# A change to a kernel

A Trainium2 kernel in raw Bass. Each change is traced through the code before it is run; then its result is given, and at the end why.

## The inputs

From the reference program:

~~~python
kernel_name = 'mk_perceiver_d1_seqx_r4_1a2707'
~~~

The reference program's inputs, by name, type and shape:

~~~text
x: float32 [4, 256, 256]
ctx_768: float32 [4, 4096, 192]
L0_xattn_wq: float32 [256, 256]
L0_xattn_bq: float32 [256]
L0_xattn_wk: float32 [256, 192]
L0_xattn_bk: float32 [256]
L0_xattn_wv: float32 [256, 192]
L0_xattn_bv: float32 [256]
L0_xattn_wo: float32 [256, 256]
L0_xattn_bo: float32 [256]
L0_attn_w_qkv: float32 [256, 768]
L0_attn_b_qkv: float32 [768]
L0_attn_w_out: float32 [256, 256]
L0_attn_b_out: float32 [256]
L0_ffn_Wr: float32 [256, 16]
L0_ffn_br: float32 [16]
L0_ffn_W1: float32 [16, 256, 1024]
L0_ffn_b1: float32 [16, 1024]
L0_ffn_W2: float32 [16, 1024, 256]
L0_ffn_b2: float32 [16, 256]
~~~

## The kernel

This version passes the check below. Parts that the changes do not touch are left out, as marked.

~~~python
from contextlib import ExitStack
import numpy as np
import concourse.bass as bass
from concourse import mybir
F32 = mybir.dt.float32
BF16 = mybir.dt.bfloat16
U32 = mybir.dt.uint32
I32 = mybir.dt.int32
ACT = mybir.ActivationFunctionType
# ... lines 10 to 15 stand in the diff
TOK = BATCH * SEQ
TT = TOK // P
KE = EMB // P
KC = CTX // 2
GH = 4
GROUPS = BATCH * HEADS // GH
NG = HEADS // GH
KT = KV // P
CH = 512
NCH = KV // CH
VW = HD + 1
SLOTS = 6
K_PART = (0, 0, 0, 1, 1, 2)
Q_PART = (0, 1, 2, 0, 1, 0)
STK = SLOTS * HD
# ... lines 31 to 36 stand in the diff
HC = HID // P
SLOT_TILES = NSEL * TOK // P + BANKS - 1
class Counter:
    def __init__(self, sem):
        self.sem, self.value = sem, 0
def build(nc, a, out, scratch):
    ctx = ExitStack()
    with ctx:
        def counter(name):
            return Counter(ctx.enter_context(nc.semaphore(name)))
        queue = {n: [] for n in ("pe", "act", "dve", "pool", "sp")}
        waited = {n: {} for n in queue}
        every = []
        def put(engine, make, sem, after=(), by=1):
            waits = []
            for c, v in after:
                if waited[engine].get(c, 0) < v:
                    waited[engine][c] = v
                    waits.append((c.sem, v))
            if sem is not None:
                sem.value += by
                if sem not in every:
                    every.append(sem)
            queue[engine].append((waits, make, sem.sem if sem else None, by))
            return (sem, sem.value) if sem else None
        def dma(engine, dst, src, sem, after=()):
# ... lines 63 to 76 stand in the diff
                v = v.rearrange("p (a b) -> p a b", a=shape[0])
            elif len(shape) == 3:
# ... lines 79 to 84 stand in the diff
        identf = carve((P,))
        identb = carve((P,), BF16)
        lsel = carve((P,))
        stats = carve((TT, 6))
        mv = carve((TT, 2))
# ... lines 90 to 96 stand in the diff
        dve_ln = counter("dve_ln")
        pe_lnT = counter("pe_lnT")
        act_lnT = counter("act_lnT")
        act_ln = counter("act_ln")
        dma("sp", x, a["x"], ld_const)
# ... lines 102 to 108 stand in the diff
            for i in range(TT):
                t2 = put("dve", lambda e, i=i: e.bn_aggr(mv[:, i, :], stats[:, i, :]), dve_ln, [t])
            var = rtmp[:, 0, :]
            t = put("dve", lambda e: e.tensor_scalar_add(var, mv[:, :, 1], EPS), dve_ln, [t2])
            t = put("act", lambda e: e.activation(rstd, var, ACT.Ln), act_ln, [t])
            t = put("act", lambda e: e.activation(rstd, rstd, ACT.Exp, scale=-0.5), act_ln, [t])
            sq = rtmp[:, 1, :]
            for _ in range(2):
                t = put("dve", lambda e: e.tensor_tensor(sq, rstd, rstd, ALU.mult), dve_ln, [t])
# ... lines 118 to 128 stand in the diff
                    dst = bank(banks[n % 2])
# ... lines 130 to 149 stand in the diff
        wv = carve((2, EMB))
        wo = carve((NG, EMB))
        bk = carve((KE,))
        bv = carve((NG,))
        bq = carve((KE,))
        part_max = carve((GH * 2, NCH))
        neg_max = carve((GH * 2,))
        neg_rest = carve((GH * 2,))
        neg_parts = carve((3, GH * 2), BF16)
        keep_top, top[0] = top[0], setup_at
        xn1 = carve((TT, EMB))
        xT1 = carve((KE, TOK))
        wq = carve((KE, EMB))
        qf = carve((KE, TOK))
# ... lines 164 to 171 stand in the diff
        for dst, src in ((wk, "wkT"), (wv, "wvT")):
            dma("sp", dst[0:KC], a[src], ld_w)
# ... lines 174 to 228 stand in the diff
        exp_done = []
        pv_done = []
        max_used = [None, None]
        n_max = [0]
        pieces_read = [[]]
        pieces_ready = {}
        val_written = {}
# ... lines 236 to 257 stand in the diff
                    t = dma("sp", kstack[g % 3][s * HD:(s + 1) * HD, h], pieces[row:row + HD, K_PART[s]],
                            ld_k[g % 3], after)
            k_ready[g] = t
# ... lines 261 to 267 stand in the diff
                                                      start=(k == 0), stop=(k == 1)),
                        pe_proj, opt(t_in, t_w, x_free[0]))
            ctx_used[i] = t
            sl = slice(c * CH, (c + 1) * CH)
            hi = pieces[:, 0, sl]
            t_hi = put("act", lambda e: e.activation(hi, dst, ACT.Identity, bias=bk[:, m:m + 1]), act_hi,
                       [t] + pieces_read[0])
            r = rest[c % 2]
# ... lines 276 to 282 stand in the diff
            pieces_ready[mt] = [t_hi, t]
        rest_used = [None, None]
# ... lines 285 to 291 stand in the diff
                t = put("pe", lambda e, k=k: e.matmul(dst, ctx_in[i][0:KC, k, j * P:(j + 1) * P], wv[0:KC, k],
                                                      start=(k == 0), stop=(k == 1)),
                        pe_proj, opt(t_in, t_w, x_free[0]))
            if j == CH // P - 1:
                ctx_used[i] = t
            old = pv_done[(b * NG - 1) * KT + t_] if b else None
            x_free[0] = val_written[b, t_] = put("act", lambda e: e.activation(
                vals[:, t_].rearrange("p (h w) -> p h w", w=VW)[:, :, 0:HD],
                dst.rearrange("p (h w) -> p h w", w=HD), ACT.Copy), act_val, opt(t, old, t_vones))
        def max_task(g, n):
            hq, c = divmod(n, NCH)
            h, qt = divmod(hq, 2)
            i = n_max[0] % 2
            n_max[0] += 1
# ... lines 306 to 312 stand in the diff
            t = put("dve", lambda e: e.tensor_reduce(neg_max, part_max, AX_X, ALU.max, negate=True), dve_neg,
                    [max_used[0], max_used[1]])
            t = put("dve", lambda e: e.tensor_copy(neg_parts[:, 0], neg_max), dve_neg, [t, (pe_end, pe_end.value)])
            t = put("dve", lambda e: e.tensor_tensor(neg_rest, neg_max, neg_parts[:, 0], ALU.subtract), dve_neg, [t])
            t = put("dve", lambda e: e.tensor_copy(neg_parts[:, 1], neg_rest), dve_neg, [t])
            t = put("dve", lambda e: e.tensor_tensor(neg_parts[:, 2], neg_rest, neg_parts[:, 1], ALU.subtract),
                    dve_neg, [t])
            both = bank(M_BANKS[0], 2)
            for hq in range(GH * 2):
                t2 = put("pe", lambda e, hq=hq: e.matmul(both[STK:ROWS, hq * P:(hq + 1) * P], neg_parts[:, :, hq],
                                                         identb, start=True, stop=True),
                         pe_end, [t, max_used[0], max_used[1], t_identb])
            t = put("dve", lambda e: e.tensor_copy(qstack[g % 3][STK:ROWS].rearrange("p h t -> p (h t)"),
                                                   both[STK:ROWS]), dve_neg, [t2])
            max_used[0] = max_used[1] = neg_ready[g] = t
# ... lines 328 to 341 stand in the diff
            w = opt(exp_done[n], val_written[b, t_], o_read[0], t_vones)
            for j in range(GH):
# ... lines 344 to 366 stand in the diff
            for hg in range(NG):
                t = put("pe", lambda e, hg=hg: e.matmul(xb, o_norm[:, hg, qt * P:(qt + 1) * P], w[:, hg],
                                                        start=(hg == 0), stop=(hg == NG - 1)),
                        pe_out, opt(norm_done[NG - 1], x_free[0]))
            i = b * (SEQ // P) + qt
            x_free[0] = put("dve", lambda e: e.tensor_tensor(x[:, i], xb, x[:, i], ALU.add), dve_end, [t])
        def finish_tasks(g):
            b, hg = divmod(g, NG)
            todo = {1: lambda: end_norm(hg, bv)}
            if hg == NG - 1:
                todo[3] = lambda: out_project(b, 0, wo)
                todo[4] = lambda: out_project(b, 1, wo)
            return todo
        MAXES = GH * 2 * NCH
        for s in range(-2, GROUPS + 1):
# ... lines 382 to 410 stand in the diff
        top[0] = kept
        xn2 = carve((TT, EMB))
        xT2 = carve((KE, TOK))
        wqkv = carve((KE, 3 * EMB))
        wo2 = carve((NG, EMB))
        bqkv = carve((2 * KE,))
        bv2 = carve((NG,))
        bo2 = carve((EMB,))
        wmask = carve((2, WIN))
        hmask = carve((P // HD,))
        q2 = carve((KE, TOK))
# ... lines 422 to 430 stand in the diff
        for dst, src in ((wqkv, "w_qkv"), (wo2, "w_out"), (bqkv, "b_qk"), (bv2, "b_v"), (bo2, "b_out"),
# ... lines 432 to 440 stand in the diff
                       [t_wb, (dve_ln, dve_ln.value)])
        free = [None, None]
        n = 0
        for m in range(2 * KE):
            for half in range(2):
                dst = bank(2 + n % 2)
                for k in range(KE):
                    t = put("pe", lambda e, m=m, half=half, k=k, dst=dst: e.matmul(
                        dst, wqkv[:, k, m * P:(m + 1) * P], xT2[:, k, half * CH:(half + 1) * CH],
                        start=(k == 0), stop=(k == KE - 1)), pe_qkv, opt(t_xT, t_wb, free[n % 2]))
                to = (q2 if m < KE else k2)[:, m % KE, half * CH:(half + 1) * CH]
                sc = QSCALE if m < KE else 1.0
                free[n % 2] = put("dve", lambda e, m=m, dst=dst, to=to, sc=sc: e.tensor_scalar(
                    to, dst, bqkv[:, m:m + 1], sc, ALU.add, ALU.mult), dve_qkv, [t])
                n += 1
            if m < KE:
                for j in range(P // HD):
                    t_qm = put("dve", lambda e, m=m, j=j: e.tensor_scalar_mul(
                        qm[:, m * (P // HD) + j], q2[:, m], hmask[:, j:j + 1]), dve_qkv, [free[0], free[1]])
        for i in range(TT):
            dst = bank(2 + n % 2)[:, 0:EMB]
            for k in range(KE):
                t = put("pe", lambda e, i=i, k=k, dst=dst: e.matmul(
                    dst, xT2[:, k, i * P:(i + 1) * P], wqkv[:, k, 2 * EMB:3 * EMB],
                    start=(k == 0), stop=(k == KE - 1)), pe_qkv, opt(t_xT, t_wb, free[n % 2]))
            free[n % 2] = put("dve", lambda e, i=i, dst=dst: e.tensor_copy(
# ... lines 467 to 483 stand in the diff
            for j in range(GH):
                h = hg * GH + j
                t = put("pe", lambda e, j=j, h=h: e.matmul(
# ... lines 487 to 542 stand in the diff
        xT3 = carve((KE, TOK))
        wr = carve((KE, BANKS))
        br = carve((BANKS,))
        b2 = carve((EMB,))
        bank_no = carve((BANKS,))
        tile_size = carve((TT,))
        tile_no = carve((SLOT_TILES,))
        before = carve((P,))
# ... lines 551 to 561 left out
        both = padded[:, TT:]
# ... lines 563 to 566 left out
        tiles = carve((BANKS,))
# ... lines 568 to 572 left out
        past = carve((SLOT_TILES, BANKS))
        ownerf = carve((SLOT_TILES,))
        owner = carve((SLOT_TILES,), I32)
        RING = 5
        w1s = [carve((KE, HID)) for _ in range(RING)]
        w2s = [carve((HC, EMB)) for _ in range(RING)]
        b1s = [carve((HC,)) for _ in range(RING)]
        xin = [carve((EMB,)) for _ in range(RING)]
        xTt = [carve((KE, P)) for _ in range(2)]
        hid = [carve((HC, P)) for _ in range(2)]
        yout = [carve((EMB,)) for _ in range(3)]
        picked = [carve((EMB,)) for _ in range(4)]
        ld_c = counter("ld_c")
# ... lines 586 to 592 stand in the diff
            return v.rearrange("p (o e) -> p o e", o=1).broadcast_to([P, TT, BANKS])
        def over_banks(v):
            return v.rearrange("p (t o) -> p t o", o=1).broadcast_to([P, TT, BANKS])
        for i in range(TT):
            for k in range(KE):
                t = put("pe", lambda e, i=i, k=k: e.matmul(bank(2)[:, i * BANKS:(i + 1) * BANKS],
                                                           xT3[:, k, i * P:(i + 1) * P], wr[:, k],
                                                           start=(k == 0), stop=(k == KE - 1)), pe_r, [t_xT, t_wc])
        lgp = bank(2)[:, 0:TT * BANKS].rearrange("p (t e) -> p t e", t=TT)
        t = put("dve", lambda e: e.tensor_tensor(logit, lgp, over_tiles(br), ALU.add), dve_r, [t])
        t = put("dve", lambda e: e.reduce_max(lmax, logit, AX_X), dve_r, [t])
        t = put("dve", lambda e: e.tensor_tensor(logit, logit, over_banks(lmax), ALU.subtract), dve_r, [t])
        t = put("act", lambda e: e.activation(prob, logit, ACT.Exp), act_r, [t])
        t = put("dve", lambda e: e.reduce_sum(psumr, prob, AX_X), dve_r, [t])
        t = put("dve", lambda e: e.reciprocal(prec, psumr), dve_r, [t])
# ... lines 608 to 666 left out
        pe_x, act_x, pe_h, act_h, dve_h, pe_y, dve_y = (counter(n) for n in (
# ... lines 668 to 671 left out
        def load_tile(j):
            i = j % RING
# ... lines 674 to 678 left out
                    ld_w12[i].sem, 16)
                return e.dma_start(b1s[i], a["b1"][bass.ds(owns, 1)].rearrange("o p k -> p (o k)"))
            ld_w12[i].value += 32
            w_in[j] = put("sp", weights, ld_w12[i], opt(t_owner, down_pe.get(j - RING)), 16)
        def load_rows(j):
            x_in[j] = dma("act", xin[j % RING], scratch["slots_x"][j * P:(j + 1) * P], ld_x[j % RING],
                          opt(t_rows, turned.get(j - RING)))
# ... lines 686 to 693 stand in the diff
                           opt(t, up_pe.get(j - 2)))
        def up(j):
            for hb in range(2):
                dst = bank(2 * (j % 2) + hb)
                for q in range(HC // 2):
                    hc = hb * (HC // 2) + q
                    for k in range(KE):
                        t = put("pe", lambda e, k=k, q=q, hc=hc, dst=dst: e.matmul(
                            dst[:, q * P:(q + 1) * P], w1s[j % RING][:, k, hc * P:(hc + 1) * P], xTt[j % 2][:, k],
                            start=(k == 0), stop=(k == KE - 1)), pe_h,
                            opt(w_in[j], xT_in[j], *h_in.get(j - 2, ())))
                ws = opt(t, down_pe.get(j - 2))
                for q in range(HC // 2):
# ... lines 707 to 711 left out
                    else:
                        t_a = put("act", lambda e, hc=hc, src=src: e.activation(
# ... lines 714 to 742 left out
        for i in range(TT):
            t = put("pe", lambda e, i=i: e.matmul(bank(i // 4)[0:BANKS, (i % 4) * P:(i % 4 + 1) * P], gate[:, i],
                                                  identf, start=True, stop=True), pe_r,
# ... lines 746 to 782 left out
        def _(e):
            play("pe", e)
        @block.scalar
        def _(e):
            play("act", e)
        @block.vector
        def _(e):
            play("dve", e)
        @block.gpsimd
        def _(e):
            play("pool", e)
        @block.sync
        def _(e):
            play("sp", e)
def layouts(i):
    f = np.float32
    def rows(w, k, p=P):
# ... lines 800 to 840 left out
        "tile_size": spread(P * np.arange(TT, dtype=f)),
# ... lines 842 to 845 left out
def kernel(**inputs):
# ... lines 847 to 854 left out
    scratch = {"qparts": nc.dram_tensor("qparts", (3, EMB, TOK), BF16, kind="Internal").ap()}
    for name in ("slots_x", "slots_y"):
        scratch[name] = nc.dram_tensor(name, (SLOT_TILES * P, EMB), F32, kind="Internal").ap()
# ... lines 858 to 860 left out
~~~

## The check

Each version is built for the chip and then run in the instruction-level simulator with its race detector on. The run must end, and the outputs must be finite and agree with the reference within bounds. A version can fail by a data race, a semaphore race, a deadlock, NaN or inf, wrong values, a read of memory that it has not written, or a refusal by the build. The simulator fills memory that was never written with NaN and refuses most reads of bytes that still belong to an earlier tile.

## Change 1, to the kernel above

~~~diff
--- before.py
+++ after.py
@@ -10,6 +10,7 @@
 ALU = mybir.AluOpType
 AX_X = mybir.AxisListType.X
 P = 128
+WORDS = 53000
 BATCH, SEQ, EMB = 4, 256, 256
 KV, CTX = 4096, 192
 HEADS, HD = 16, 16
@@ -31,6 +32,7 @@
 ROWS = STK + 3
 QSCALE = 1.0 / HD ** 0.5
 EPS = 1e-5
+NW = 3
 HALF = 32
 WIN = P + HALF
 BANKS, HID, NSEL = 16, 1024, 2
@@ -63,14 +65,14 @@
             return put(engine, lambda e, d=dst, s=src: e.dma_start(d, s), sem, after, 16)
         def phase_end():
             return [(c, c.value) for c in every]
-        arena = ctx.enter_context(nc.sbuf_tensor("arena", [P, 52600], F32))
+        arena = ctx.enter_context(nc.sbuf_tensor("arena", [P, WORDS], F32))
         top = [0]
         def carve(shape, dt=F32):
             n = int(np.prod(shape)) * (2 if dt == BF16 else 4)
             n = (n + 3) // 4
             v = arena[:, top[0]:top[0] + n]
             top[0] += n
-            assert top[0] <= 52600, top[0]
+            assert top[0] <= WORDS, top[0]
             if dt != F32:
                 v = v.bitcast(dt)
             if len(shape) == 2:
@@ -79,6 +81,9 @@
                 v = v.rearrange("p (a b c) -> p a b c", a=shape[0], b=shape[1])
             return v
         psum = ctx.enter_context(nc.psum_tensor("psum", [P, 8 * 512], F32))
+        S_BANKS = (0, 2)
+        M_BANKS = (4, 5)
+        X_BANK, O_BANK = 6, 7
         def bank(i, n=1):
             return psum[:, i * 512:(i + n) * 512]
         x = carve((TT, EMB))
@@ -90,7 +95,6 @@
         rstd = carve((TT,))
         rtmp = carve((2, TT))
         o_raw = carve((SEQ,))
-        o_rl = carve((SEQ,))
         o_norm = carve((NG, SEQ))
         kept = top[0]
         ld_const = counter("ld_const")
@@ -102,7 +106,7 @@
         for dst, src in ((identf, "identf"), (lsel, "lsel")):
             t_const = dma("sp", dst, a[src], ld_const)
         t_identb = put("dve", lambda e: e.tensor_copy(identb, identf), dve_ln, [t_const])
-        def layernorm_T(xT, xn, after, banks):
+        def layernorm(xn, after):
             for i in range(TT):
                 put("dve", lambda e, i=i: e.bn_stats(stats[:, i, :], x[:, i, :]), dve_ln, after)
             t = (dve_ln, dve_ln.value)
@@ -118,11 +122,11 @@
                 t = put("dve", lambda e: e.tensor_tensor(sq, sq, var, ALU.mult), dve_ln, [t])
                 t = put("dve", lambda e: e.tensor_scalar(sq, sq, -0.5, 1.5, ALU.mult, ALU.add), dve_ln, [t])
                 t = put("dve", lambda e: e.tensor_tensor(rstd, rstd, sq, ALU.mult), dve_ln, [t])
-            norm = []
-            for i in range(TT):
-                norm.append(put("dve", lambda e, i=i: e.tensor_scalar(
-                    xn[:, i, :], x[:, i, :], mv[:, i, 0:1], rstd[:, i:i + 1], ALU.subtract, ALU.mult), dve_ln, [t]))
-            done, n = [], 0
+            return [put("dve", lambda e, i=i: e.tensor_scalar(
+                xn[:, i, :], x[:, i, :], mv[:, i, 0:1], rstd[:, i:i + 1], ALU.subtract, ALU.mult), dve_ln, [t])
+                for i in range(TT)]
+        def turn_rows(xT, xn, norm, banks):
+            n = 0
             evac = [None] * 2
             for k in range(KE):
                 for half in range(TT // 4):
@@ -130,20 +134,18 @@
                     for j in range(4):
                         i = 4 * half + j
                         w = [norm[i], t_const] + ([evac[n % 2]] if evac[n % 2] else [])
-                        t = put("pe", lambda e, i=i, j=j, k=k, dst=dst: e.matmul(
-                            dst[:, j * P:(j + 1) * P], xn[:, i, k * P:(k + 1) * P], identf, start=True, stop=True),
-                            pe_lnT, w)
+                        t = put("pe", lambda e, i=i, j=j, k=k, dst=dst: e.transpose(
+                            dst[:, j * P:(j + 1) * P], xn[:, i, k * P:(k + 1) * P], identf), pe_lnT, w)
                     evac[n % 2] = put("act", lambda e, k=k, half=half, dst=dst: e.activation(
                         xT[:, k, half * CH:(half + 1) * CH], dst, ACT.Copy), act_lnT, [t])
-                    done.append(evac[n % 2])
                     n += 1
-            return done[-1]
+            return evac[1]
         kstack = [carve((GH, KV), BF16) for _ in range(3)]
-        setup_at = top[0]
+        setup_at = top[0] - 2 * GH * KV // 2
         pieces = carve((3, KV), BF16)
         vals = carve((KT, HEADS * VW))
         ctx_in = [carve((2, CH)) for _ in range(2)]
-        wts = [carve((GH * SEQ,)) for _ in range(2)]
+        wts = [carve((GH * SEQ,)) for _ in range(NW)]
         qstack = [carve((GH, SEQ), BF16) for _ in range(3)]
         rest = [carve((CH,)) for _ in range(2)]
         wk = carve((2, EMB))
@@ -164,8 +166,7 @@
         bo_bc = carve((EMB,))
         qparts = carve((3, KE, TOK), BF16)
         qrest = carve((CH,))
-        blank = carve((EMB,))
-        assert top[0] <= keep_top
+        assert top[0] <= setup_at + 2 * GH * KV // 2
         top[0] = keep_top
         ld_w = counter("ld_w")
         dma("sp", wq, a["wqT"], ld_w)
@@ -174,55 +175,54 @@
         for dst, src in ((wo, "woT"), (bk, "bk"), (bv, "bv"), (bq, "bq"), (bo_bc, "bo")):
             t_w = dma("sp", dst, a[src], ld_w)
         pool_set = counter("pool_set")
-        for s in range(3):
-            t_ones = put("pool", lambda e, s=s: e.memset(kstack[s][STK:ROWS], 1.0), pool_set)
+        t_ones = [put("pool", lambda e: e.memset(kstack[0][STK:ROWS], 1.0), pool_set)]
+        t_vones = put("pool", lambda e: e.memset(vals.rearrange("p t (h w) -> p t h w", w=VW)[:, :, :, HD], 1.0),
+                      pool_set, t_ones)
         dve_set = counter("dve_set")
-        t_zero = put("dve", lambda e: e.memset(psum[:, :], 0.0), dve_set)
-        t_blank0 = put("pool", lambda e: e.memset(blank, 0.0), pool_set, [t_ones])
-        st_blank = counter("st_blank")
-        for j in range(SLOT_TILES):
-            t_blank = dma("sp", scratch["slots_x"][j * P:(j + 1) * P], blank, st_blank, [t_blank0])
-        t_xT = layernorm_T(xT1, xn1, [t_const, t_zero], (0, 1))
-        pe_q, dve_q, act_q, st_q = counter("pe_q"), counter("dve_q"), counter("act_q"), counter("st_q")
-        free = [None, None]
-        for m in range(KE):
-            for half in range(2):
-                n = 2 * m + half
-                dst = bank(2 + n % 2)
-                for k in range(KE):
-                    t = put("pe", lambda e, m=m, half=half, k=k, dst=dst: e.matmul(
-                        dst, wq[:, k, m * P:(m + 1) * P], xT1[:, k, half * CH:(half + 1) * CH],
-                        start=(k == 0), stop=(k == KE - 1)), pe_q, [t_xT, t_w] + [f for f in [free[n % 2]] if f])
-                sl = slice(half * CH, (half + 1) * CH)
-                free[n % 2] = t = put("dve", lambda e, m=m, sl=sl, dst=dst: e.tensor_scalar(
-                    qf[:, m, sl], dst, bq[:, m:m + 1], QSCALE, ALU.add, ALU.mult), dve_q, [t])
-                t = put("dve", lambda e, m=m, sl=sl: e.tensor_copy(qparts[:, 0, m, sl], qf[:, m, sl]), dve_q, [t])
-                t = put("dve", lambda e, m=m, sl=sl: e.tensor_tensor(
-                    qrest, qf[:, m, sl], qparts[:, 0, m, sl], ALU.subtract), dve_q, [t])
-                t = put("dve", lambda e, m=m, sl=sl: e.tensor_copy(qparts[:, 1, m, sl], qrest), dve_q, [t])
-                t = put("dve", lambda e, m=m, sl=sl: e.tensor_tensor(
-                    qparts[:, 2, m, sl], qrest, qparts[:, 1, m, sl], ALU.subtract), dve_q, [t])
-        qd = scratch["qparts"].rearrange("s (k p) t -> s p k t", p=P)
-        for s in range(3):
-            t_qd = dma("sp", qd[s], qparts[:, s], st_q, [t])
-        for i in range(TT):
-            t_bo = put("dve", lambda e, i=i: e.tensor_tensor(x[:, i, :], x[:, i, :], bo_bc, ALU.add), dve_q,
-                       [t_w, (dve_ln, dve_ln.value)])
-        setup_done = phase_end()
-        t_vones = put("pool", lambda e: e.memset(vals.rearrange("p t (h w) -> p t h w", w=VW)[:, :, :, HD], 1.0),
-                      pool_set, setup_done)
-        S_BANKS = (0, 2)
-        M_BANKS = (4, 5)
-        X_BANK, O_BANK = 6, 7
+        t_zero = put("dve", lambda e: e.memset(bank(O_BANK), 0.0), dve_set)
+        pe_q, dve_q, st_q = counter("pe_q"), counter("dve_q"), counter("st_q")
+        setup = {}
+        def normalise():
+            setup["rows"] = layernorm(xn1, [t_const])
+            for i in range(TT):
+                put("dve", lambda e, i=i: e.tensor_tensor(x[:, i, :], x[:, i, :], bo_bc, ALU.add), dve_q,
+                    [t_w, (dve_ln, dve_ln.value)])
+        def project_q():
+            t_xT = turn_rows(xT1, xn1, setup["rows"], (0, 1))
+            free, sub = [None, None], None
+            for m in range(KE):
+                for half in range(2):
+                    n = 2 * m + half
+                    dst = bank(2 + n % 2)
+                    for k in range(KE):
+                        t = put("pe", lambda e, m=m, half=half, k=k, dst=dst: e.matmul(
+                            dst, wq[:, k, m * P:(m + 1) * P], xT1[:, k, half * CH:(half + 1) * CH],
+                            start=(k == 0), stop=(k == KE - 1)), pe_q, [t_xT, t_w] + ([free[n % 2]] if n > 1 else []))
+                    sl = slice(half * CH, (half + 1) * CH)
+                    free[n % 2] = t = put("dve", lambda e, m=m, sl=sl, dst=dst: e.tensor_scalar(
+                        qf[:, m, sl], dst, bq[:, m:m + 1], QSCALE, ALU.add, ALU.mult), dve_q, [t])
+                    t = put("dve", lambda e, m=m, sl=sl: e.tensor_copy(qparts[:, 0, m, sl], qf[:, m, sl]), dve_q, [t])
+                    t = put("dve", lambda e, m=m, sl=sl: e.tensor_tensor(
+                        qrest, qf[:, m, sl], qparts[:, 0, m, sl], ALU.subtract), dve_q, [t] + ([sub] if sub else []))
+                    t = put("dve", lambda e, m=m, sl=sl: e.tensor_copy(qparts[:, 1, m, sl], qrest), dve_q, [t])
+                    sub = t = put("dve", lambda e, m=m, sl=sl: e.tensor_tensor(
+                        qparts[:, 2, m, sl], qrest, qparts[:, 1, m, sl], ALU.subtract), dve_q, [t])
+            qd = scratch["qparts"].rearrange("s (k p) t -> s p k t", p=P)
+            for s in range(3):
+                setup["q"] = dma("act", qd[s], qparts[:, s], st_q, [t])
+            setup["done"] = [setup["q"], (dve_q, dve_q.value), (pe_q, pe_q.value)]
+            for s in (1, 2):
+                t_ones.append(put("pool", lambda e, s=s: e.memset(kstack[s][STK:ROWS], 1.0), pool_set,
+                                  setup["done"] + [t_ones[-1], t_vones, (pool_part, pool_part.value)]))
         pe_proj, pe_score, pe_max, pe_pv, pe_end = (counter(n) for n in ("pe_proj", "pe_score", "pe_max", "pe_pv", "pe_end"))
         act_hi, act_exp, act_val = counter("act_hi"), counter("act_exp"), counter("act_val")
         dve_rest, dve_max, dve_end, dve_neg = (counter(n) for n in ("dve_rest", "dve_max", "dve_end", "dve_neg"))
         pool_part = counter("pool_part")
-        ld_ctx = [counter(f"ld_ctx{i}") for i in range(2)]
+        ld_ctx = [counter(f"ld_ctx{i}") for i in range(len(ctx_in))]
         ld_k = [counter(f"ld_k{i}") for i in range(3)]
         ld_q = [counter(f"ld_q{i}") for i in range(3)]
         x_free = [None]
-        ctx_used = [None, None]
+        ctx_used = [None] * len(ctx_in)
         n_ctx = [0]
         ctx_now = [None]
         scores_done = {}
@@ -236,22 +236,36 @@
         k_ready, q_ready, neg_ready = {}, {}, {}
         def opt(*t):
             return [v for v in t if v]
-        def load_ctx(b, c):
-            i = n_ctx[0] % 2
+        chunks = []
+        for s in range(-2, GROUPS):
+            if s % 2 == 0 and s + 2 < GROUPS:
+                chunks += [((s + 2) // NG, c) for c in range(NCH)]
+            if s % NG == NG - 1 and (s + 1) // NG < BATCH:
+                chunks += [((s + 1) // NG, c) for c in range(NCH)]
+        loaded = []
+        def load_ctx():
+            n = len(loaded)
+            if n < len(chunks):
+                b, c = chunks[n]
+                i = n % len(ctx_in)
+                loaded.append(dma("sp", ctx_in[i][0:KC], a["ctxT"][b, :, :, c * CH:(c + 1) * CH], ld_ctx[i],
+                                  opt(ctx_used[i])))
+        def next_ctx():
+            n = n_ctx[0]
             n_ctx[0] += 1
-            t = dma("sp", ctx_in[i][0:KC], a["ctxT"][b, :, :, c * CH:(c + 1) * CH], ld_ctx[i],
-                    opt(ctx_used[i]) + setup_done)
-            return i, t
+            load_ctx()
+            return n % len(ctx_in), loaded[n]
+        load_ctx()
         def load_q(g):
             b, hg = divmod(g, NG)
-            after = opt(scores_done.get(g - 3)) + setup_done + [t_qd]
+            after = opt(scores_done.get(g - 3)) + [setup["q"]]
             for s in range(SLOTS):
                 src = scratch["qparts"][Q_PART[s], hg * GH * HD:(hg + 1) * GH * HD, b * SEQ:(b + 1) * SEQ]
                 t = dma("sp", qstack[g % 3][s * HD:(s + 1) * HD], src.rearrange("(h d) t -> d h t", d=HD),
                         ld_q[g % 3], after)
             q_ready[g] = t
         def scatter_k(g):
-            after = opt(scores_done.get(g - 3), *pieces_ready[g // 2])
+            after = opt(scores_done.get(g - 3), *pieces_ready[g // 2]) + (setup["done"] if g else [])
             for h in range(GH):
                 row = ((g % 2) * GH + h) * HD
                 for s in range(SLOTS):
@@ -261,7 +275,7 @@
             pieces_read[0] = opt(*pieces_read[0]) + [t]
         def project_k(mt, c):
             b, m = divmod(mt, 2)
-            i, t_in = load_ctx(b, c)
+            i, t_in = next_ctx()
             dst = bank(X_BANK)
             for k in range(2):
                 t = put("pe", lambda e, k=k: e.matmul(dst, wk[0:KC, k, m * P:(m + 1) * P], ctx_in[i][0:KC, k],
@@ -276,7 +290,8 @@
             t_r = put("dve", lambda e: e.scalar_tensor_tensor(r, dst, bk[:, m:m + 1], hi, ALU.add, ALU.subtract),
                       dve_rest, opt(t_hi, rest_used[c % 2]))
             x_free[0] = t_r
-            t = put("pool", lambda e: e.tensor_copy(pieces[:, 1, sl], r), pool_part, [t_r] + pieces_read[0])
+            t = put("pool", lambda e: e.tensor_copy(pieces[:, 1, sl], r), pool_part,
+                    [t_r, (pool_set, pool_set.value)] + pieces_read[0])
             t = put("pool", lambda e: e.tensor_tensor(pieces[:, 2, sl], r, pieces[:, 1, sl], ALU.subtract),
                     pool_part, [t])
             rest_used[c % 2] = t
@@ -285,7 +300,7 @@
         def project_v(b, t_):
             c, j = divmod(t_, CH // P)
             if j == 0:
-                ctx_now[0] = load_ctx(b, c)
+                ctx_now[0] = next_ctx()
             i, t_in = ctx_now[0]
             dst = bank(X_BANK)[:, 0:EMB]
             for k in range(2):
@@ -306,7 +321,7 @@
             dst = bank(M_BANKS[i])
             t = put("pe", lambda e: e.matmul(dst, qstack[g % 3][0:STK, h, qt * P:(qt + 1) * P],
                                              kstack[g % 3][0:STK, h, c * CH:(c + 1) * CH], start=True, stop=True),
-                    pe_max, opt(k_ready[g], q_ready[g], max_used[i]) + setup_done)
+                    pe_max, opt(k_ready[g], q_ready[g], max_used[i]))
             max_used[i] = put("dve", lambda e: e.reduce_max(part_max[:, hq, c:c + 1], dst, AX_X), dve_max,
                               opt(t, (dve_neg, dve_neg.value)))
         def max_end(g):
@@ -328,14 +343,14 @@
         def scores(g, t_):
             n = g * KT + t_
             dst = bank(S_BANKS[n % 2], 2)
-            w = opt(k_ready[g], neg_ready[g], exp_done[n - 2] if n >= 2 else None, t_ones) + setup_done
+            w = opt(k_ready[g], neg_ready[g], exp_done[n - 2] if n >= 2 else None, t_ones[g % 3])
             for h in range(GH):
                 t = put("pe", lambda e, h=h: e.matmul(dst[:, h * SEQ:(h + 1) * SEQ],
                                                       kstack[g % 3][0:ROWS, h, t_ * P:(t_ + 1) * P],
                                                       qstack[g % 3][0:ROWS, h], start=True, stop=True), pe_score, w)
             scores_done[g] = t
-            exp_done.append(put("act", lambda e: e.activation(wts[n % 2], dst, ACT.Exp), act_exp,
-                                opt(t, pv_done[n - 2] if n >= 2 else None) + setup_done))
+            exp_done.append(put("act", lambda e: e.activation(wts[n % NW], dst, ACT.Exp), act_exp,
+                                opt(t, pv_done[n - NW] if n >= NW else None)))
         def weigh(g, t_):
             n = g * KT + t_
             b, hg = divmod(g, NG)
@@ -344,23 +359,23 @@
                 h = hg * GH + j
                 t = put("pe", lambda e, j=j, h=h: e.matmul(
                     bank(O_BANK)[32 * j:32 * j + VW, 0:SEQ], vals[:, t_, h * VW:(h + 1) * VW],
-                    wts[n % 2][:, j * SEQ:(j + 1) * SEQ], start=(t_ == 0), stop=(t_ == KT - 1)), pe_pv, w)
+                    wts[n % NW][:, j * SEQ:(j + 1) * SEQ], start=(t_ == 0), stop=(t_ == KT - 1)), pe_pv, w)
             pv_done.append(t)
         o_read = [t_zero]
         norm_done = {}
         def end_copy(last):
-            o_read[0] = put("dve", lambda e: e.tensor_copy(o_raw, bank(O_BANK)[:, 0:SEQ]), dve_end,
-                            opt(last, (pe_end, pe_end.value)))
+            o_read[0] = put("act", lambda e: e.activation(o_raw, bank(O_BANK)[:, 0:SEQ], ACT.Copy), act_end,
+                            opt(last, (pe_end, pe_end.value), (dve_end, dve_end.value)))
         def end_norm(hg, bias):
             xb = bank(X_BANK)[:, 0:SEQ]
             t = put("pe", lambda e: e.matmul(xb, lsel, o_raw, start=True, stop=True), pe_end,
                     opt(o_read[0], x_free[0]))
-            x_free[0] = t = put("dve", lambda e: e.reciprocal(o_rl, xb), dve_end, [t])
-            t = put("dve", lambda e: e.tensor_tensor(o_norm[:, hg], o_raw, o_rl, ALU.mult), dve_end,
-                    opt(t, (pe_out, pe_out.value)))
+            x_free[0] = t = put("dve", lambda e: e.reciprocal(o_norm[:, hg], xb), dve_end,
+                                [t, (pe_out, pe_out.value)])
+            t = put("dve", lambda e: e.tensor_tensor(o_norm[:, hg], o_raw, o_norm[:, hg], ALU.mult), dve_end, [t])
             norm_done[hg] = put("dve", lambda e: e.tensor_scalar_add(o_norm[:, hg], o_norm[:, hg], bias[:, hg:hg + 1]),
                                 dve_end, [t])
-        pe_out = counter("pe_out")
+        pe_out, act_end = counter("pe_out"), counter("act_end")
         x_done = []
         def out_project(b, qt, w):
             xb = bank(X_BANK)[:, 0:EMB]
@@ -382,29 +397,38 @@
             nxt = s + 1
             if s % 2 != 0 and s + 2 < GROUPS:
                 scatter_k(s + 2)
-            if s + 2 < GROUPS:
+            if 0 <= s and s + 2 < GROUPS:
                 load_q(s + 2)
+            if s == -2:
+                normalise()
             todo = finish_tasks(s - 1) if s >= 1 else {}
             given = 0
-            for t_ in range(KT + 1):
+            for t_ in range(KT + 2):
                 if 0 <= s < GROUPS and t_ < KT:
                     scores(s, t_)
-                if 0 <= nxt < GROUPS:
-                    while given < min(MAXES, (t_ + 1) * MAXES // (KT - 4)):
+                def maxes(upto):
+                    nonlocal given
+                    while 0 <= nxt < GROUPS and given < min(MAXES, upto):
                         max_task(nxt, given)
                         given += 1
-                    if t_ == KT - 3:
-                        max_end(nxt)
-                if t_ > 0 and 0 <= s < GROUPS:
-                    weigh(s, t_ - 1)
+                maxes((2 * t_ + 1) * MAXES // (2 * KT - 2))
+                if t_ == KT and 0 <= nxt < GROUPS:
+                    max_end(nxt)
+                if t_ > 1 and 0 <= s < GROUPS:
+                    weigh(s, t_ - 2)
+                maxes((2 * t_ + 2) * MAXES // (2 * KT - 2))
                 if t_ in todo:
                     todo[t_]()
                 if s % 2 == 0 and (s + 2) // 2 < GROUPS // 2 and t_ % 2 == 1 and t_ < 2 * NCH:
                     project_k((s + 2) // 2, t_ // 2)
                     if t_ // 2 == NCH - 1:
                         scatter_k(s + 2)
-                if s % NG == NG - 1 and (s + 1) // NG < BATCH and t_ > 0:
-                    project_v((s + 1) // NG, t_ - 1)
+                if s % NG == NG - 1 and (s + 1) // NG < BATCH and t_ > 1:
+                    project_v((s + 1) // NG, t_ - 2)
+            if s == -2:
+                project_q()
+                load_q(0)
+                load_q(1)
             if 0 <= s < GROUPS:
                 end_copy(pv_done[-1])
         fresh = phase_end()
@@ -422,9 +446,9 @@
         qm = carve((HEADS, TOK))
         k2 = carve((KE, TOK))
         vals2 = carve((TT, HEADS * VW))
-        biased = [carve((GH, WIN)) for _ in range(2)]
-        nmax = [carve((GH,)) for _ in range(2)]
-        wt2 = [carve((GH, WIN)) for _ in range(2)]
+        biased = [carve((GH, WIN)) for _ in range(3)]
+        nmax = [carve((GH,)) for _ in range(3)]
+        wt2 = [carve((GH, WIN)) for _ in range(3)]
         wTa = [carve((GH * P,)) for _ in range(2)]
         wTb = [carve((GH * P,)) for _ in range(2)]
         ld_b = counter("ld_b")
@@ -432,9 +456,14 @@
                          (wmask, "wmask"), (hmask, "hmask")):
             t_wb = dma("sp", dst, a[src], ld_b, fresh)
         pool_b = counter("pool_b")
+        blank = carve((EMB,))
+        t = put("pool", lambda e: e.memset(blank, 0.0), pool_b, fresh)
+        st_blank = counter("st_blank")
+        for j in range(SLOT_TILES):
+            t_blank = dma("sp", scratch["slots_x"][j * P:(j + 1) * P], blank, st_blank, [t])
         t_vones = put("pool", lambda e: e.memset(vals2.rearrange("p t (h w) -> p t h w", w=VW)[:, :, :, HD], 1.0),
-                      pool_b, fresh)
-        t_xT = layernorm_T(xT2, xn2, fresh, (0, 1))
+                      pool_b, fresh + [t])
+        t_xT = turn_rows(xT2, xn2, layernorm(xn2, fresh), (0, 1))
         pe_qkv, dve_qkv = counter("pe_qkv"), counter("dve_qkv")
         for i in range(TT):
             t_bo = put("dve", lambda e, i=i: e.tensor_tensor(x[:, i], x[:, i], bo2, ALU.add), dve_qkv,
@@ -467,17 +496,19 @@
                 vals2[:, i].rearrange("p (h w) -> p h w", w=VW)[:, :, 0:HD],
                 dst.rearrange("p (h w) -> p h w", w=HD)), dve_qkv, [t, t_vones])
             n += 1
+        for i in range(2):
+            t_edge = put("pool", lambda e, i=i: e.memset(wTb[i], 0.0), pool_b, fresh + [(pool_b, pool_b.value)])
         qkv_done = [free[0], free[1], t_qm, t_vones]
-        pe_s2, dve_s2, act_s2, pe_t2, act_t2, dve_t2, pe_v2 = (counter(n) for n in (
-            "pe_s2", "dve_s2", "act_s2", "pe_t2", "act_t2", "dve_t2", "pe_v2"))
+        pe_s2, dve_s2, act_s2, pe_t2, act_t2, pe_v2 = (counter(n) for n in (
+            "pe_s2", "dve_s2", "act_s2", "pe_t2", "act_t2", "pe_v2"))
         s_read = [None, None]
         t_read = [None, None]
-        w_read = [None, None]
+        w_read = [None] * 3
         wT_read = [None, None]
         soft = {}
         def softmax2(u):
             b, hg, qt = u // 8, (u // 2) % 4, u % 2
-            i = u % 2
+            i, r = u % 2, u % 3
             at = b * SEQ + qt * (SEQ - WIN)
             tok = b * SEQ + qt * P
             dst = bank(2 * i, 2).rearrange("p (h w) -> p h w", h=GH)[:, :, 0:WIN]
@@ -487,56 +518,66 @@
                     dst[:, j], qm[:, h, tok:tok + P], k2[:, h // (P // HD), at:at + WIN], start=True, stop=True),
                     pe_s2, opt(s_read[i]) + qkv_done)
             s_read[i] = t = put("dve", lambda e: e.tensor_tensor(
-                biased[i], dst, wmask[:, qt:qt + 1].broadcast_to([P, GH, WIN]), ALU.add), dve_s2, opt(t, w_read[i]))
-            t = put("dve", lambda e: e.tensor_reduce(nmax[i], biased[i], AX_X, ALU.max, negate=True), dve_s2, [t])
+                biased[r], dst, wmask[:, qt:qt + 1].broadcast_to([P, GH, WIN]), ALU.add), dve_s2, opt(t, w_read[r]))
+            t = put("dve", lambda e: e.tensor_reduce(nmax[r], biased[r], AX_X, ALU.max, negate=True), dve_s2, [t])
             for j in range(GH):
-                t2 = put("act", lambda e, j=j: e.activation(wt2[i][:, j], biased[i][:, j], ACT.Exp,
-                                                            bias=nmax[i][:, j:j + 1]), act_s2, opt(t, w_read[i]))
+                t2 = put("act", lambda e, j=j: e.activation(wt2[r][:, j], biased[r][:, j], ACT.Exp,
+                                                            bias=nmax[r][:, j:j + 1]), act_s2, opt(t, w_read[r]))
             soft[u] = t2
+        def halves(u):
+            b, qt = u // 8, u % 2
+            full_at, edge_at, lo = ((0, P, 0), (HALF, 0, P - HALF))[qt]
+            return full_at, edge_at, lo, 2 * b + qt, 2 * b + 1 - qt
+        wT_done = {}
+        def turn2(u):
+            i, r = u % 2, u % 3
+            full_at, edge_at, lo, _, _ = halves(u)
+            for j in range(GH):
+                ta = put("pe", lambda e, j=j: e.transpose(bank(4)[:, j * P:(j + 1) * P],
+                                                          wt2[r][:, j, full_at:full_at + P], identf),
+                         pe_t2, opt(soft[u], t_read[0]))
+            for j in range(GH):
+                tb = put("pe", lambda e, j=j: e.matmul(bank(5)[lo:lo + HALF, j * P:(j + 1) * P],
+                                                       wt2[r][:, j, edge_at:edge_at + HALF],
+                                                       identf, start=True, stop=True), pe_t2, opt(t_read[1]))
+            w_read[r] = tb
+            t_read[0] = put("act", lambda e: e.activation(wTa[i], bank(4), ACT.Copy), act_t2, opt(ta, wT_read[i]))
+            t_read[1] = put("act", lambda e: e.activation(wTb[i][lo:lo + HALF], bank(5)[lo:lo + HALF], ACT.Copy),
+                            act_t2, opt(tb, wT_read[i], t_edge))
+            wT_done[u] = (t_read[0], t_read[1])
         def weigh2(u):
             b, hg, qt = u // 8, (u // 2) % 4, u % 2
             i = u % 2
-            full, edge = ((0, P), (P, 0)) if qt == 0 else ((HALF, P), (0, P - HALF))
-            ft, et = 2 * b + qt, 2 * b + 1 - qt
-            lo = edge[1]
-            for j in range(GH):
-                put("pe", lambda e, j=j: e.matmul(bank(4)[:, j * P:(j + 1) * P], wt2[i][:, j, full[0]:full[0] + P],
-                                                  identf, start=True, stop=True), pe_t2, opt(soft[u], t_read[0]))
-            t_a = (pe_t2, pe_t2.value)
-            for j in range(GH):
-                t = put("pe", lambda e, j=j: e.matmul(bank(5)[lo:lo + HALF, j * P:(j + 1) * P],
-                                                      wt2[i][:, j, edge[0]:edge[0] + HALF],
-                                                      identf, start=True, stop=True), pe_t2, opt(t_read[1]))
-            w_read[i] = t
-            t_read[0] = ta = put("act", lambda e: e.activation(wTa[i], bank(4), ACT.Copy), act_t2,
-                                 opt(t_a, wT_read[i]))
-            t_read[1] = tb = put("dve", lambda e: e.tensor_copy(wTb[i][lo:lo + HALF], bank(5)[lo:lo + HALF]),
-                                 dve_t2, opt(t, wT_read[i]))
+            _, _, _, ft, et = halves(u)
             o = bank(O_BANK)
             for j in range(GH):
                 h = hg * GH + j
                 put("pe", lambda e, j=j, h=h: e.matmul(
                     o[32 * j:32 * j + VW, qt * P:(qt + 1) * P], vals2[:, ft, h * VW:(h + 1) * VW],
-                    wTa[i][:, j * P:(j + 1) * P], start=True, stop=False), pe_v2, opt(ta, o_read[0]) + qkv_done)
+                    wTa[i][:, j * P:(j + 1) * P], start=True, stop=False), pe_v2,
+                    opt(wT_done[u][0], o_read[0]) + qkv_done)
             for j in range(GH):
                 h = hg * GH + j
                 t = put("pe", lambda e, j=j, h=h: e.matmul(
-                    o[32 * j:32 * j + VW, qt * P:(qt + 1) * P], vals2[lo:lo + HALF, et, h * VW:(h + 1) * VW],
-                    wTb[i][lo:lo + HALF, j * P:(j + 1) * P], start=False, stop=True,
-                    tile_position=(lo, 32 * j)), pe_v2, [tb])
+                    o[32 * j:32 * j + VW, qt * P:(qt + 1) * P], vals2[:, et, h * VW:(h + 1) * VW],
+                    wTb[i][:, j * P:(j + 1) * P], start=False, stop=True), pe_v2, [wT_done[u][1]])
             wT_read[i] = t
             if qt == 1:
                 end_copy(t)
+        def finish2(u):
+            b, hg, qt = u // 8, (u // 2) % 4, u % 2
+            if qt == 1:
                 end_norm(hg, bv2)
-                if hg == NG - 1:
-                    out_project(b, 0, wo2)
-                    out_project(b, 1, wo2)
+        def project2(u):
+            b, hg, qt = u // 8, (u // 2) % 4, u % 2
+            if qt == 1 and hg == NG - 1:
+                out_project(b, 0, wo2)
+                out_project(b, 1, wo2)
         UNITS = BATCH * NG * 2
-        for u in range(UNITS + 1):
-            if u < UNITS:
-                softmax2(u)
-            if u:
-                weigh2(u - 1)
+        for u in range(UNITS + 5):
+            for lag, step in enumerate((softmax2, None, turn2, weigh2, finish2, project2)):
+                if step and 0 <= u - lag < UNITS:
+                    step(u - lag)
         fresh = phase_end()
         top[0] = kept
         xn3 = carve((TT, EMB))
@@ -586,7 +627,7 @@
         for dst, src in ((wr, "Wr"), (br, "br"), (b2[0:BANKS], "b2"), (bank_no, "bank_no"),
                          (tile_size, "tile_size"), (tile_no, "tile_no"), (before, "before"), (ones, "ones")):
             t_wc = dma("sp", dst, a[src], ld_c, fresh)
-        layernorm_T(xT3, xn3, fresh, (0, 1))
+        turn_rows(xT3, xn3, layernorm(xn3, fresh), (0, 1))
         t_xT = (act_lnT, act_lnT.value)
         pe_r, dve_r, act_r = counter("pe_r"), counter("dve_r"), counter("act_r")
         def over_tiles(v):
@@ -686,8 +727,8 @@
         def turn(j):
             dst = bank(6 + j % 2)[:, 0:KE * P]
             for k in range(KE):
-                t = put("pe", lambda e, k=k: e.matmul(dst[:, k * P:(k + 1) * P], xin[j % RING][:, k * P:(k + 1) * P],
-                                                      identf, start=True, stop=True), pe_x,
+                t = put("pe", lambda e, k=k: e.transpose(dst[:, k * P:(k + 1) * P],
+                                                         xin[j % RING][:, k * P:(k + 1) * P], identf), pe_x,
                         opt(x_in[j], xT_in.get(j - 2)))
             turned[j] = t
             xT_in[j] = put("dve", lambda e: e.tensor_copy(xTt[j % 2].rearrange("p k t -> p (k t)"), dst), act_x,
~~~

### Trace

1. Hunks in order.
- `WORDS` 53000 replaces 52600; `NW = 3`; bank constants move up; `o_rl` goes.
- `layernorm_T` splits into `layernorm` and `turn_rows`; fp32 identity matmuls become `e.transpose`.
- `setup_at` moves back over `kstack[1..2]`; `wts` has three buffers; `blank` moves to phase 2.
- Setup: memsets of `kstack[0]` and `vals` come first; only `O_BANK` is zeroed; `normalise` and `project_q` become functions; `setup_done` goes.
- Context loads are prefetched through `chunks`; `load_q`, `scatter_k`, `project_k` and `scores` get new waits, and `max_task` loses `setup_done`.
- `end_copy` moves to ACT with `act_end`; the reciprocal writes `o_norm`.
- Main loop: `KT + 2` trips, `weigh` and `project_v` lag 2.
- Phase 2: three-slot rings, `turn2` split out, `wTb` zeroed, six-stage loop.
- Phase 3: transposes.

2. Space. Sizes: TT=8, KE=2, NG=4, KT=32, NCH=8. In words: x 2048, identf 128, identb 64, lsel 128, stats 48, mv 16, rstd 8, rtmp 16, o_raw 256, o_norm 1024 give 3736. kstack 24576, pieces 6144, vals 8704, ctx_in 2048, wts 3072, qstack 1536, rest 1024, wk 512, wv 512, wo 1024, biases 8, part_max 64, neg 8+8+12 give 49252. The total is 52988, under 53000. The arena is 212000 bytes per partition. The Trainium skill, "SBUF — State Buffer", gives about 208 KiB usable, so about 800 bytes remain. The setup region holds 2048+2048+512+2048+256+3072+512 = 10496 words of 16384.

3. Who owns the setup bytes? They now lie in `kstack[1..2]`. The memsets of rows 96:99 wait on `setup["done"]`: `st_q` at 48, `dve_q`, `pe_q`. The `bo_bc` adds count on `dve_q`, the DMA loads precede through `t_w`, and `xn1` reads precede `pe_q` through `t_xT`. `evac[1]` is the fourth evacuation, so `act_lnT` at 4. `scatter_k(1)` at s=-1 adds `setup["done"]`; `scatter_k(0)` writes `kstack[0]`, outside the region.

4. Banks in setup. At s=-2 the order is `normalise`, eight `project_k` on bank 6, `scatter_k(0)`, `project_q` on banks 0 to 3. All groups open with `start=True`. Score matmuls reuse banks 0 to 3 after `neg_ready[0]`, which follows `max_task`, `q_ready[0]` and `setup["q"]`. That chain covers the evacuations.

5. Prefetch. The order of `chunks` is K0 (s=-2), V0 (s=-1), K (s=0), K (s=2), V1 (s=3), matching the calls. Call n loads chunk n+1 into slot (n+1)%2 and waits on `ctx_used` of chunk n-1, already recorded at c-1 or at j=3. The previous increment of that `ld_ctx` was awaited by the matmuls behind that value. The last call finds n = len(chunks) and loads nothing.

6. Max schedule. MAXES=64. At t_=0 the bounds are 1 and 2; at t_=30 the second is 62·64//62 = 64. `max_end` at t_=32 follows all tasks. `part_max` rewrites wait on `dve_neg`.

7. `wts` and `vals`. `exp n` waits on `pv_done[n-3]`; at trip t_ weighs up to t_-3 are recorded. At n=32 the list holds 32 entries. `project_v(b, t_-2)` follows `weigh(s, t_-2)` in the same trip, and index (4b-1)·32+t_ is that weigh. The ones column is awaited through `t_vones`.

8. Pool neighbours. The `vals` memset waits on `t_ones`, the first `pieces` copy on `pool_set` at 2, the later memsets on `pool_part`. At s=0 the copy waits on `pool_set` at 4. No cycle appears: `setup["done"]` needs nothing from Pool after s=-2.

9. `end_copy` and `end_norm`, phase 1. The ACT write of `o_raw` waits on `pe_end` (the `lsel` read) and `dve_end` (the multiply). The first read of bank 7 covers partitions unwritten by matmul; `t_zero` zeroed them, ordered through `o_read[0]`, `weigh`, `last`. The reciprocal into `o_norm` waits on `pe_out`; the multiply reads `o_raw` after `o_read[0]` through the PE chain. Earlier DVE writes to `o_norm[:, hg]` are covered since `end_copy` waited on `dve_end`.

10. `wTb`. Slot i equals qt, so `lo` is fixed per buffer: 0 for slot 0, 96 for slot 1. The other 96 partitions stay zero and multiply finite `vals2` rows. The copy waits on `t_edge`, `pool_b` at 4, each memset chained. The full-depth matmul equals the old one.

11. Phase 2 rings. Trip U runs `softmax2(U)`, `turn2(U-2)`, `weigh2(U-3)`, `finish2(U-4)`, `project2(U-5)`. `softmax2(3)` finds `w_read[0]` from `turn2(0)` at U=2; it follows `soft[0]`, so `biased`, `nmax` and `wt2` are free. `turn2(2)` at U=4 finds `wT_read[0]` from `weigh2(0)` at U=3. The edge matmuls wait on `t_read[1]` only, but the PE queue has already waited on `soft[u]` for the transposes before them.

12. Is `o_raw` overwritten before `end_norm`? `end_copy(1)` is at U=4, `end_norm` at U=5, `end_copy(3)` at U=6 with current `pe_end` and `dve_end`. `weigh2(2)` at U=5 waits on `o_read[0]` before writing bank 7. `weigh2(3)` inherits that wait on the PE queue. For u=7: copy at U=10, norm at U=11, projection at U=12. `end_norm(0)` of the next batch, u=9, is at U=13 and waits on `pe_out`. For u=31 the projection is at U=36, the last trip.

13. Accumulation in bank 7. Each j has its own quadrant; `start=True` then `start=False` for one unit complete before the next unit's start. The Trainium skill, "PSUM — Partial Sum Buffer", says the first flag clears bits and keeps data, so the qt=0 columns survive. With 17 output partitions at 32·j the tile position follows the output start, as in `weigh`.

14. Bank 6 in phase 2. `x_free[0]` chains reciprocal and x adds. The x adds against the `bo2` adds are ordered through `qkv_done`, whose `dve_qkv` values are later.

15. Removed zeroing of banks 0 to 6. Reads: `bank(5)[lo:lo + HALF]`, `both[STK:ROWS]`, `dst[..., 0:WIN]`, all just written. Phase 3 reads in lines 608 to 782 are partly left out; banks 0 to 6 have by then been written over all partitions in phase 1.

16. `blank` and transposes. `blank` is read by DMAs on `st_blank`, included in the next `phase_end`; `t_blank` stays defined. The transposes have fp32 SBUF input, fp32 `identf`, fp32 PSUM output, 128×128; the same skill page says transposes write the input dtype uncast. Four per bank accumulate nothing.

17. Weighing. No fault is certain. The riskiest new access is the overlay of setup data on `kstack[1..2]`, closed by `setup["done"]` in `scatter_k` and the memsets; next is the arena, about 800 bytes under the limit. The forecast is a pass.

Verdict before the run: it passes the check (chance of passing: 66 in 100).

### Result

The version passed the check.

## Why change 1 passed

A near version failed with a data race:

~~~text
PsumBankConflict: PSUM bank conflict (core 0): PE WRITE(psum) and the earlier PE WRITE(psum) both use PSUM bank 7, partitions 0-31, and nothing orders them: the earlier instruction is PE instruction #5789 and engine PE is only synchronized with PE instructions through #5784. PSUM collision: two Tensor Engine matmuls from different row tiles (stationary operands at SBUF partitions 0 and 96, tiling mode 32x32) write the same PSUM bank quadrant (partitions 0-16 and 0-16) without ordering. The PE array runs different row tiles of one tiling mode concurrently; on trn2 this is NRT error 1004 (PSUM_COLLISION) at 4 or more fp32 columns per matmul and silently wrong sums at 1-2 columns.
[cut]
~~~

From that version to this one:

~~~diff
--- before.py
+++ after.py
@@ -497,4 +497,6 @@
                 dst.rearrange("p (h w) -> p h w", w=HD)), dve_qkv, [t, t_vones])
             n += 1
+        for i in range(2):
+            t_edge = put("pool", lambda e, i=i: e.memset(wTb[i], 0.0), pool_b, fresh + [(pool_b, pool_b.value)])
         qkv_done = [free[0], free[1], t_qm, t_vones]
         pe_s2, dve_s2, act_s2, pe_t2, act_t2, pe_v2 = (counter(n) for n in (
@@ -542,10 +544,10 @@
             t_read[0] = put("act", lambda e: e.activation(wTa[i], bank(4), ACT.Copy), act_t2, opt(ta, wT_read[i]))
             t_read[1] = put("act", lambda e: e.activation(wTb[i][lo:lo + HALF], bank(5)[lo:lo + HALF], ACT.Copy),
-                            act_t2, opt(tb, wT_read[i]))
+                            act_t2, opt(tb, wT_read[i], t_edge))
             wT_done[u] = (t_read[0], t_read[1])
         def weigh2(u):
             b, hg, qt = u // 8, (u // 2) % 4, u % 2
             i = u % 2
-            _, _, lo, ft, et = halves(u)
+            _, _, _, ft, et = halves(u)
             o = bank(O_BANK)
             for j in range(GH):
@@ -558,7 +560,6 @@
                 h = hg * GH + j
                 t = put("pe", lambda e, j=j, h=h: e.matmul(
-                    o[32 * j:32 * j + VW, qt * P:(qt + 1) * P], vals2[lo:lo + HALF, et, h * VW:(h + 1) * VW],
-                    wTb[i][lo:lo + HALF, j * P:(j + 1) * P], start=False, stop=True,
-                    tile_position=(lo, 32 * j)), pe_v2, [wT_done[u][1]])
+                    o[32 * j:32 * j + VW, qt * P:(qt + 1) * P], vals2[:, et, h * VW:(h + 1) * VW],
+                    wTb[i][:, j * P:(j + 1) * P], start=False, stop=True), pe_v2, [wT_done[u][1]])
             wT_read[i] = t
             if qt == 1:
~~~

The riskiest place is the second matmul loop of `weigh2`. The six-stage loop moves `end_norm` and `out_project` out of `weigh2`, and `turn2(U-2)` is issued before `weigh2(U-3)`. The near version kept the 32-row edge matmul, `vals2[lo:lo + HALF, ...]` with `tile_position=(lo, 32 * j)`. `lo` alternates between 0 and 96, and both units write quadrant j of bank 7. The message names stationary partitions 0 and 96 and output partitions 0-16, likely the j=0 edge matmuls of a qt=0 unit and the qt=1 unit after it.

The rule comes from the message, and the Trainium skill, "PSUM — Partial Sum Buffer", agrees: different row tiles of one tiling mode writing one bank and quadrant collide unless software orders them. In `weigh2` for qt=1, PE waits on `wT_done[u]`, whose copies wait on `wT_read[1]` from two units back, so no wait covers the previous unit's edge matmuls. In the old kernel, `tb` came after transposes issued behind the previous edge matmuls; likely that completed later PE instruction ordered them.

The passing version reads `vals2[:, et, ...]` and `wTb[i][:, ...]` over all 128 partitions, so one row tile remains. `memset(wTb[i], 0.0)` makes the extra 96 rows add zero, and `t_edge` orders it before the copy. A chip run: not run.

The trace in hindsight. Step 10 came closest: it verified the zeroed `wTb`, the fixed `lo` per slot and `t_edge`, but treated the full-depth matmul only as equal in value. No step named the row-tile collision it removes; step 13 checked bank 7 for written-bits and for the column tile only, not for row tiles.

Step 15's "banks 0 to 6 have by then been written over all partitions in phase 1" holds by the printed matmuls of `scores`, `max_task` and `project_k`; only the phase 3 reads in the left-out lines could not be checked. The sums 3736, 49252, 52988 and 10496 recount. The result settles the arena size and fp32 transposes for the build and simulator.

To carry over. When a pipeline is re-lagged so that matmuls of one tiling mode with different `tile_position` rows write the same PSUM bank and quadrant, check that a wait or an explicit drain on PE covers the earlier matmul's completion; queue order does not order different row tiles of one tiling mode. A full-depth matmul over zeroed rows avoids the pair.
